# A change to a kernel

A Trainium2 kernel in raw Bass. Each change is traced through the code before it is run; then its result is given, and at the end why.

## The inputs

From the reference program:

~~~python
kernel_name = 'mk_conv_preact_d1_conv_nchw256_r4_664ca6'
_drawn_inputs = setup_inputs
def setup_inputs(seed: int=0):
    np.random.seed(seed)
    _w = jnp.asarray
    def _rec_inputs():
        import jax
        import jax.numpy as jnp
        _gk = jax.random.key(seed)
        x = -0.0003929 + 0.9999 * jax.random.normal(jax.random.fold_in(_gk, 1), (16, 64, 16, 16), jnp.float32)
        return x
    x = _rec_inputs()
    def _L0_conv_setup():
        import jax, jax.numpy as jnp
        import numpy as np
        HEADS = 8
        DIM_HEAD = 16
        DIM = 64
        HIDDEN = HEADS * DIM_HEAD
        EPS = 1e-05
        def group_norm(x, w, b, groups, eps=EPS):
            B, C, H, W = x.shape
            xg = x.reshape(B, groups, C // groups, H, W)
            mu = xg.mean(axis=(2, 3, 4), keepdims=True)
            var = xg.var(axis=(2, 3, 4), keepdims=True)
            xg = (xg - mu) * jax.lax.rsqrt(var + eps)
            x = xg.reshape(B, C, H, W)
            return x * w[None, :, None, None] + b[None, :, None, None]
        key = jax.random.key(seed)
        ks = jax.random.split(key, 4)
        B, H, W = (16, 16, 16)
        x = jax.random.normal(ks[0], (B, DIM, H, W), dtype=jnp.float32)
        qkv_w = jax.random.normal(ks[1], (3 * HIDDEN, DIM), dtype=jnp.float32) * 0.02
        qkv_b = jnp.zeros((3 * HIDDEN,), dtype=jnp.float32)
        out_w = jax.random.normal(ks[2], (DIM, HIDDEN), dtype=jnp.float32) * 0.02
        out_b = jnp.zeros((DIM,), dtype=jnp.float32)
        gn1_w = jnp.ones((DIM,), dtype=jnp.float32)
        gn1_b = jnp.zeros((DIM,), dtype=jnp.float32)
        gn2_w = jnp.ones((DIM,), dtype=jnp.float32)
        gn2_b = jnp.zeros((DIM,), dtype=jnp.float32)
        return {'x': x, 'gn1_w': gn1_w, 'gn1_b': gn1_b, 'qkv_w': qkv_w, 'qkv_b': qkv_b, 'out_w': out_w, 'out_b': out_b, 'gn2_w': gn2_w, 'gn2_b': gn2_b}
    _L0_conv_all = _L0_conv_setup()
    _L0_conv_in = {k: v for k, v in _L0_conv_all.items() if k in ('gn1_w', 'gn1_b', 'qkv_w', 'qkv_b', 'out_w', 'out_b', 'gn2_w', 'gn2_b')}
    del _L0_conv_all
    return {'x': x, 'L0_conv_gn1_w': _L0_conv_in['gn1_w'], 'L0_conv_gn1_b': _L0_conv_in['gn1_b'], 'L0_conv_qkv_w': _L0_conv_in['qkv_w'], 'L0_conv_qkv_b': _L0_conv_in['qkv_b'], 'L0_conv_out_w': _L0_conv_in['out_w'], 'L0_conv_out_b': _L0_conv_in['out_b'], 'L0_conv_gn2_w': _L0_conv_in['gn2_w'], 'L0_conv_gn2_b': _L0_conv_in['gn2_b']}
def setup_inputs(seed=0):
    import zlib
    import numpy as np
    out = dict(_drawn_inputs(seed))
    spreads = {'L0_conv_gn1_w': (1.0, 0.6),
     'L0_conv_gn1_b': (0.0, 0.507),
     'L0_conv_qkv_b': (0.0, 0.1),
     'L0_conv_out_b': (0.0, 0.1),
     'L0_conv_gn2_w': (1.0, 0.2),
     'L0_conv_gn2_b': (0.0, 0.1)}
    factors = {'L0_conv_qkv_w': 3.233}
    for name, (base, spread) in spreads.items():
        noise = np.random.default_rng([zlib.crc32(name.encode()), seed]).standard_normal(out[name].shape)
        drawn = base * np.exp(spread * noise) if base else spread * noise
        out[name] = jnp.asarray(drawn.astype(out[name].dtype))
    for name, factor in factors.items():
        out[name] = (out[name] * factor).astype(out[name].dtype)
    return out
~~~

## The kernel

This version passes the check below. Parts that the changes do not touch are left out, as marked.

~~~python
import numpy as np
import concourse.bass as bass
import concourse.mybir as mybir
from contextlib import ExitStack
F32 = mybir.dt.float32
F32R = mybir.dt.float32r
ALU = mybir.AluOpType
ACT = mybir.ActivationFunctionType
AX = mybir.AxisListType
IMAGES, CHANNELS, SIDE = 16, 64, 16
PIX = SIDE * SIDE
HEADS, DIM = 8, 16
HIDDEN = HEADS * DIM
PAIRS = IMAGES // 2
P = 2 * CHANNELS
CHUNKS = PIX // 128
BLOCKS = 2 * CHUNKS
GROUPS = 32
# ... lines 19 to 33 stand in the diff
        def sb(name, shape, dt=F32):
            return ctx.enter_context(nc.sbuf_tensor(name, shape, dt))
        def sem(name):
            return ctx.enter_context(nc.semaphore(name))
        def bank(name, shape):
            return ctx.enter_context(nc.psum_tensor(name, shape, F32))
# ... lines 40 to 46 stand in the diff
        bhigh = sb("bhigh", [P, 3 * HIDDEN], F32R)
        bsplit = sb("bsplit", [P, 3 * HIDDEN], F32R)
        ones = sb("ones", [P, 512], F32R)
        scales = sb("scales", [P, 512], F32R)
        xstat = sb("xstat", [P, PAIRS, 6])
        xmv = sb("xmv", [P, PAIRS, 2])
# ... lines 53 to 61 stand in the diff
        coef_p = sb("coef_p", [P, PAIRS])
        mean_r = sb("mean_r", [P, PAIRS])
        rest0 = sb("rest0", [P, PAIRS])
        xn = sb("xn", [P, 2, PIX])
        kmx = sb("kmx", [128, BLOCKS * HEADS])
        ek = sb("ek", [128, 2, BLOCKS * HIDDEN])
        tree = sb("tree", [128, BLOCKS * HEADS, 8])
        tree2 = sb("tree2", [128, BLOCKS * HEADS, 4])
        tree3 = sb("tree3", [128, BLOCKS * HEADS, 2])
        ks = sb("ks", [128, 2, BLOCKS * HEADS])
        rks = sb("rks", [128, BLOCKS * HEADS])
        vs = sb("vs", [128, 2, BLOCKS * HIDDEN])
        nqmax = sb("nqmax", [HIDDEN, 2, 2])
# ... lines 75 to 81 stand in the diff
        oc = sb("oc", [P, 2, PIX])
        osq = sb("osq", [P, PIX])
        ssq = sb("ssq", [P, 2])
        ve = sb("ve", [P, 2])
        orstd = sb("orstd", [P, 2])
        coef_o = sb("coef_o", [P, 2])
        skip = sb("skip", [P, PAIRS, PIX])
        res = sb("res", [P, PAIRS, PIX])
# ... lines 90 to 106 stand in the diff
        tree_step = sem("tree_step")
        ksum_ready, rks_ready, vs_ready = sem("ksum_ready"), sem("rks_ready"), sem("vs_ready")
        qmax_ready, qexp_ready, rq_ready = sem("qmax_ready"), sem("qexp_ready"), sem("rq_ready")
        ctx_done, ctxm_ready, fold_done, fold_ready = (
            sem("ctx_done"), sem("ctxm_ready"), sem("fold_done"), sem("fold_ready"))
        out_done, nb_ready = sem("out_done"), sem("nb_ready")
        ssq_ready, oc_ready, var_done = sem("ssq_ready"), sem("oc_ready"), sem("var_done")
        ve_ready, gn2_ready, coef_o_ready = sem("ve_ready"), sem("gn2_ready"), sem("coef_o_ready")
        skip_ready, res_ready = sem("skip_ready"), sem("res_ready")
        stored = sem("stored")
        def rows(image):
            return slice(image * CHANNELS, (image + 1) * CHANNELS)
# ... lines 119 to 125 stand in the diff
            if value > 0:
                eng.wait_ge(semaphore, value)
        def group_of(p):
            return next(g for g, (a, b) in enumerate(GROUPED) if p < b)
        def of(tensor, p):
            return tensor[:, p:p + 1]
        block = ctx.enter_context(nc.Block())
        @block.sync
        def _(sp):
            x_pair = x.rearrange("(p b) c n -> p (b c) n", b=2)
            o_pair = out.rearrange("(p b) c n -> p (b c) n", b=2)
            for n, (a, b) in enumerate(GROUPED):
                sp.dma_start(x_sb[:, a:b, :], x_pair[a:b].rearrange("p c n -> c p n")).then_inc(x_in[n], DMA)
            for p in range(PAIRS):
                sp.wait_ge(res_ready, p + 1)
                sp.dma_start(o_pair[p], res[:, p, :]).then_inc(stored, DMA)
# ... lines 142 to 158 stand in the diff
                r = p % 2
                pool.wait_ge(kexp_ready, p + 1)
                wait(pool, tree_step, 3 * p)
                e = ek[:, r, :].rearrange("p (g d) -> p g d", d=DIM)
                nc.gpsimd.tensor_tensor(tree[:], e[:, :, 0:8], e[:, :, 8:16], ALU.add).then_inc(tree_step, 1)
                pool.wait_ge(tree_step, 3 * p + 1)
                nc.gpsimd.tensor_tensor(tree2[:], tree[:, :, 0:4], tree[:, :, 4:8],
                                        ALU.add).then_inc(tree_step, 1)
                pool.wait_ge(tree_step, 3 * p + 2)
                wait(pool, ksum_ready, p)
                nc.gpsimd.tensor_tensor(tree3[:], tree2[:, :, 0:2], tree2[:, :, 2:4],
                                        ALU.add).then_inc(tree_step, 1)
                pool.wait_ge(tree_step, 3 * p + 3)
                wait(pool, rks_ready, p - 1)
                nc.gpsimd.tensor_tensor(ks[:, r, :], tree3[:, :, 0], tree3[:, :, 1],
                                        ALU.add).then_inc(ksum_ready, 1)
            def gn2_scale(p):
                if not there(p):
                    return
                r = p % 2
                pool.wait_ge(ve_ready, p + 1)
                wait(pool, coef_o_ready, p - 1)
                nc.gpsimd.tensor_tensor(orstd[:, r:r + 1], ve[:, r:r + 1], minus_half[:, 0:1],
                                        ALU.pow).then_inc(gn2_ready, 1)
# ... lines 183 to 203 stand in the diff
        def _(act):
            act.dma_start(par_avg[:], params).then_inc(par_in, DMA)
            act.dma_start(w_all[:, 0:3 * HIDDEN + CHANNELS], weights).then_inc(w_in, DMA)
            act.wait_ge(b_zero, 1)
            act.dma_start(brow[0:97:32, :], b_qkv).then_inc(b_in, DMA)
            act.dma_start(mats[:], matrices).then_inc(mats_in, DMA)
            act.preload_act_table(ACT.Exp)
            def bias_high():
# ... lines 212 to 225 stand in the diff
                r = p % 2
                act.wait_ge(ksub_ready, p + 1)
                nc.scalar.activation(ek[:, r, :], ek[:, r, :], ACT.Exp).then_inc(kexp_ready, 1)
            def query_exp(p):
                if not there(p):
                    return
                r = p % 2
                act.wait_ge(qmax_ready, p + 1)
                wait(act, out_done, p - 1)
                wait(act, rq_ready, p - 1)
                for image in range(2):
                    last = nc.scalar.activation(eq[:, r, image, :], q_ps[:, image, 0, :], ACT.Exp,
                                                bias=nqmax[:, r, image:image + 1],
                                                accum_out=qs[:, r, image:image + 1])
                last.then_inc(qexp_ready, 1)
            def fold_copy(p):
# ... lines 242 to 248 stand in the diff
                    last = nc.scalar.activation(fold[:, r, image, :], o_ps[r][:, folded(image)],
                                                ACT.Copy, scale=rq[:, r, image:image + 1])
                last.then_inc(fold_ready, 1)
            def squares(p):
                if not there(p):
# ... lines 254 to 257 left out
                wait(act, var_done, p - 1)
                nc.scalar.activation(osq[:], o_ps[r][:, 0:PIX], ACT.Square, bias=of(nb, r),
                                     accum_out=of(ssq, r)).then_inc(ssq_ready, 1)
            def centred(p):
                if not there(p):
                    return
                r = p % 2
# ... lines 265 to 282 stand in the diff
            fold_copy(PAIRS - 1)
            squares(PAIRS - 1)
            centred(PAIRS - 1)
        @block.tensor
        def _(pe):
            def warm_up(count, to):
                for n in range(count):
                    nc.tensor.matmul(to, ones[:, 0:128], ones[:], start=True, stop=True,
                                     skip_group_check=True)
# ... lines 292 to 311 stand in the diff
                                               xn[rows(image), r, chunk * 128:(chunk + 1) * 128],
                                               w_f[rows(image), KV], start=False, stop=(chunk == CHUNKS - 1),
                                               skip_group_check=True)
                        if chunk == CHUNKS - 1:
                            ins.then_inc(kv_done[image], 1)
            def queries(p):
                if not there(p):
# ... lines 319 to 324 stand in the diff
                for image in range(2):
                    nc.tensor.matmul(q_ps[:, image, 0, :], w_f[rows(image), Q], xn[rows(image), r, :],
                                     start=False, stop=True, skip_group_check=True).then_inc(q_done[image], 1)
            def context(p):
                if not there(p):
# ... lines 330 to 351 stand in the diff
                r = p % 2
                pe.wait_ge(fold_ready, p + 1)
                for image in range(2):
                    nc.tensor.matmul(o_ps[r][rows(image), MEAN:MEAN + 1],
                                           qs[:, r, image:image + 1].broadcast_to([HIDDEN, CHANNELS]),
                                           fold[:, r, image, CHANNELS:FOLDS], start=True, stop=True,
                                           skip_group_check=True)
            def outputs(p):
                if not there(p):
                    return
                r = p % 2
                pe.wait_ge(fold_ready, p + 1)
                pe.wait_ge(qexp_ready, p + 1)
                for image in range(2):
                    ins = nc.tensor.matmul(o_ps[r][rows(image), 0:PIX], fold[:, r, image, 0:CHANNELS],
                                           eq[:, r, image, :], start=True, stop=True, skip_group_check=True)
                ins.then_inc(out_done, 1)
            def variance(p):
                if not there(p):
                    return
# ... lines 372 to 466 stand in the diff
            def sum_output_weights():
                nc.vector.tensor_reduce(wo_sb[:, CHANNELS:FOLDS], wo_sb[:, 0:CHANNELS], AX.X,
                                        ALU.add).then_inc(wsum_step, 1)
            def mean_output_weights():
                dve.wait_ge(wsum_step, 1)
                nc.vector.tensor_scalar(wo_sb[:, CHANNELS:FOLDS], wo_sb[:, CHANNELS:FOLDS], 1.0 / IMAGE_SIZE,
                                        None, ALU.mult).then_inc(wsum_ready, 1)
            def prepare_bias():
                dve.wait_ge(bhigh_ready, 1)
                nc.vector.scalar_tensor_tensor(out=bsplit[:], in0=bhigh[:].bitcast(F32),
                                               scalar=par[:, LOW_ROW:LOW_ROW + 1], in1=brow[:],
                                               op0=ALU.mult, op1=ALU.add).then_inc(b_ready, 1)
# ... lines 479 to 485 left out
            def key_max(p):
                if not there(p):
                    return
                for image in range(2):
                    dve.wait_ge(kv_done[image], p + 1)
                wait(dve, ksub_ready, p)
                nc.vector.tensor_reduce(kmx[:], half_of(p, 0), AX.X, ALU.max).then_inc(kmax_ready, 1)
            def key_shift(p):
                if not there(p):
# ... lines 495 to 501 stand in the diff
                if not there(p):
                    return
                for image in range(2):
                    dve.wait_ge(q_done[image], p + 1)
                wait(dve, qexp_ready, p - 1)
                nc.vector.tensor_reduce(nqmax[:, p % 2, :], q_ps[:, :, 0, :], AX.X, ALU.max,
                                        negate=True).then_inc(qmax_ready, 1)
            def key_norm(p):
# ... lines 510 to 512 left out
                wait(dve, vs_ready, p)
                nc.vector.reciprocal(rks[:], ks[:, p % 2, :]).then_inc(rks_ready, 1)
            def last_key_sums():
# ... lines 516 to 518 left out
                nc.vector.tensor_reduce(ks[:, p % 2, :], ek[:, p % 2, :].rearrange("p (g d) -> p g d", d=DIM),
                                        AX.X, ALU.add).then_inc(ksum_ready, 1)
            def scale_values(p):
                if not there(p):
# ... lines 523 to 529 stand in the diff
                if not there(p):
                    return
                r = p % 2
# ... lines 533 to 546 stand in the diff
                r = p % 2
                wait(dve, obc_ready, 1)
                dve.wait_ge(out_done, p + 1)
                wait(dve, oc_ready, p - 1)
                nc.vector.tensor_tensor(of(nb, r), obc[:], o_ps[r][:, MEAN:MEAN + 1],
                                        ALU.subtract).then_inc(nb_ready, 1)
            def variance_eps(p):
                if not there(p):
                    return
                r = p % 2
                dve.wait_ge(var_done, p + 1)
                wait(dve, gn2_ready, p - 1)
                nc.vector.tensor_scalar(of(ve, r), o_ps[r][:, VAR:VAR + 1], 1.0 / PIX, EPS, ALU.mult,
                                        ALU.add).then_inc(ve_ready, 1)
            def output_scale(p):
                if not there(p):
                    return
                r = p % 2
                dve.wait_ge(gn2_ready, p + 1)
                nc.vector.tensor_scalar(of(coef_o, r), of(orstd, r), par[:, GN2_W:GN2_W + 1], None,
                                        ALU.mult).then_inc(coef_o_ready, 1)
            def finish(p):
                if not there(p):
                    return
                r = p % 2
                dve.wait_ge(coef_o_ready, p + 1)
                dve.wait_ge(oc_ready, p + 1)
                dve.wait_ge(skip_ready, p + 1)
                nc.vector.scalar_tensor_tensor(out=res[:, p, :], in0=oc[:, r, :], scalar=of(coef_o, r),
                                               in1=skip[:, p, :], op0=ALU.mult,
                                               op1=ALU.add).then_inc(res_ready, 1)
# ... lines 578 to 628 stand in the diff
            output_scale(PAIRS - 2)
            finish(PAIRS - 2)
            variance_eps(PAIRS - 1)
            output_scale(PAIRS - 1)
            finish(PAIRS - 1)
def kernel(**inputs):
    import concourse.bacc as bacc
    from concourse.bass_utils import run_bass_kernel_spmd
    arr = {k: np.ascontiguousarray(v) for k, v in inputs.items()}
    c = np.arange(P)
    names = ("gn1_w", "gn1_b", "out_b", "gn2_w", "gn2_b")
    low_row = np.where(c % 64 < 32, 0.0, -1.0).astype(np.float32)
# ... lines 641 to 648 stand in the diff
        "weights": np.concatenate([np.concatenate([arr["L0_conv_qkv_w"].T] * 2), arr["L0_conv_out_w"].T], axis=1),
        "b_qkv": np.stack([arr["L0_conv_qkv_b"]] * 4),
        "matrices": matrices,
# ... lines 652 to 659 left out
~~~

## The check

Each version is built for the chip and then run in the instruction-level simulator with its race detector on. The run must end, and the outputs must be finite and agree with the reference within bounds. A version can fail by a data race, a semaphore race, a deadlock, NaN or inf, wrong values, a read of memory that it has not written, or a refusal by the build. The simulator fills memory that was never written with NaN and refuses most reads of bytes that still belong to an earlier tile.

## Change 1, to the kernel above

~~~diff
--- before.py
+++ after.py
@@ -19,15 +19,18 @@
 GROUP_CH = CHANNELS // GROUPS
 EPS = 1e-5
 QSCALE = DIM ** -0.5
-GROUPED = ((0, 1), (1, 3), (3, 5), (5, 8))
-GN_STEPS = 6
+GROUPED = ((0, 1), (1, 2), (2, 4), (4, 8))
 DMA = 16
 GN1_W, GN1_B, OUT_B, GN2_W, GN2_B, LOW_ROW, PARAMS = range(7)
-CENTER, AVG_IMAGE, HEAD_MASK, MATRICES = range(4)
+TILE = 64
+TILES = HIDDEN // TILE
+CENTER, AVG_IMAGE, MATRICES = slice(0, P), slice(P, 2 * P), 2 * P + TILE
+HEAD_MASK = slice(2 * P, 2 * P + TILE)
 Q, KV = slice(0, HIDDEN), slice(HIDDEN, 3 * HIDDEN)
 FOLDS = CHANNELS + 1
 IMAGE_SIZE = CHANNELS * PIX
-WARM = (5, 6, 2, 2, 4)
+EARLY = 2
+WARM = (7, 3, 2, 3)
 def attention_kernel(nc, x, params, weights, b_qkv, matrices, out):
     ctx = ExitStack()
     with ctx:
@@ -40,7 +43,7 @@
         x_sb = sb("x_sb", [P, PAIRS, PIX])
         par_avg = sb("par_avg", [P, PARAMS + P])
         par, avg_group = par_avg[:, 0:PARAMS], par_avg[:, PARAMS:PARAMS + P]
-        mats = sb("mats", [P, MATRICES, P])
+        mats = sb("mats", [P, MATRICES])
         w_all = sb("w_all", [P, 3 * HIDDEN + FOLDS])
         w_f, wo_sb = w_all[:, 0:3 * HIDDEN], w_all[:, 3 * HIDDEN:]
         brow = sb("brow", [P, 3 * HIDDEN])
@@ -53,9 +56,11 @@
         dev = sb("dev", [P, PAIRS])
         dev2 = sb("dev2", [P, PAIRS])
         gvar = sb("gvar", [P, PAIRS])
-        pow_in = sb("pow_in", [P, PAIRS, 2])
-        rstd = sb("rstd", [P, PAIRS, 2])
-        minus_half = sb("minus_half", [P, 2 * PAIRS])
+        minus_mean_x = sb("minus_mean_x", [P, PAIRS])
+        scaled_mean = sb("scaled_mean", [P, PAIRS])
+        pow_in = sb("pow_in", [P, 2, PAIRS])
+        rstd = sb("rstd", [P, 2, PAIRS])
+        minus_half = sb("minus_half", [P, PAIRS])
         coef_a = sb("coef_a", [P, PAIRS])
         mean_a = sb("mean_a", [P, PAIRS])
         coef_b = sb("coef_b", [P, PAIRS])
@@ -75,7 +80,7 @@
         eq = sb("eq", [HIDDEN, 2, 2, PIX])
         qs = sb("qs", [HIDDEN, 2, 2])
         rq = sb("rq", [HIDDEN, 2, 2])
-        ctxm = sb("ctxm", [HIDDEN, 2, HIDDEN])
+        ctxm = sb("ctxm", [HIDDEN, 2, TILE])
         fold = sb("fold", [HIDDEN, 2, 2, FOLDS])
         obc = sb("obc", [P, 1])
         nb = sb("nb", [P, 2])
@@ -90,17 +95,22 @@
         kv_ps = [bank(f"kv_ps{u}", [128, 2, CHUNKS, 2, HEADS, DIM]) for u in range(2)]
         q_ps = bank("q_ps", [128, 2, 2, PIX])
         o_ps = [bank(f"o_ps{u}", [128, 512]) for u in range(2)]
-        MEAN, VAR = PIX, PIX + 1
+        MEAN, VAR = PIX + 2 * TILE, PIX + 2 * TILE + 1
+        AVG, OBC = 512 - 2 * PAIRS, 512 - 2 * PAIRS - 1
         gavg_banks = (o_ps[0], o_ps[1]) * 2
         x_in = [sem(f"x_in{n}") for n in range(len(GROUPED))]
         par_in, mats_in, w_in, b_in = (sem(n) for n in ("par_in", "mats_in", "w_in", "b_in"))
-        b_zero, ones_ready = sem("b_zero"), sem("ones_ready")
+        half_ready, b_zero, ones_ready, scales_ready = sem("half_ready"), sem("b_zero"), sem("ones_ready"), sem("scales_ready")
         w_ready, bhigh_ready, b_ready = sem("w_ready"), sem("bhigh_ready"), sem("b_ready")
         wsum_step, wsum_ready = sem("wsum_step"), sem("wsum_ready")
-        obc_done, obc_ready = sem("obc_done"), sem("obc_ready")
+        obc_ready = sem("obc_ready")
         xstat_ready, xmv_ready, gavg_done = sem("xstat_ready"), sem("xmv_ready"), sem("gavg_done")
-        gn_step, pow_ready, rstd_ready = sem("gn_step"), sem("pow_ready"), sem("rstd_ready")
-        coef_ready, xn_ready = sem("coef_ready"), sem("xn_ready")
+        dev_ready, dev2_ready, gvar_ready = sem("dev_ready"), sem("dev2_ready"), sem("gvar_ready")
+        mean_x_ready, scaled_ready = sem("mean_x_ready"), sem("scaled_ready")
+        pow_ready, rstd_ready, mean_a_ready = sem("pow_ready"), sem("rstd_ready"), sem("mean_a_ready")
+        pow0_ready, rstd0_ready, mean_r_ready = sem("pow0_ready"), sem("rstd0_ready"), sem("mean_r_ready")
+        coef_ready, rest_ready = sem("coef_ready"), sem("rest_ready")
+        xn_ready = [sem(f"xn_ready{u}") for u in range(2)]
         kv_done = [sem(f"kv_done{n}") for n in range(2)]
         q_done = [sem(f"q_done{n}") for n in range(2)]
         kmax_ready, ksub_ready, kexp_ready = sem("kmax_ready"), sem("ksub_ready"), sem("kexp_ready")
@@ -119,7 +129,7 @@
         def folded(image):
             return slice(image * FOLDS, (image + 1) * FOLDS)
         def context_of(r):
-            return o_ps[r][:, PIX:PIX + 2 * HIDDEN].rearrange("p (i d) -> p i d", i=2)
+            return o_ps[r][:, PIX:PIX + 2 * TILE].rearrange("p (i d) -> p i d", i=2)
         def there(p):
             return 0 <= p < PAIRS
         def wait(eng, semaphore, value):
@@ -142,17 +152,17 @@
             sp.wait_ge(stored, DMA * PAIRS)
         @block.gpsimd
         def _(pool):
-            nc.gpsimd.memset(brow[:], 0.0).then_inc(b_zero, 1)
-            nc.gpsimd.memset(minus_half[:], -0.5)
-            nc.gpsimd.memset(ones[:].bitcast(F32), 1.0).then_inc(ones_ready, 1)
-            nc.gpsimd.memset(scales[:].bitcast(F32), QSCALE).then_inc(ones_ready, 1)
+            nc.gpsimd.memset(minus_half[:], -0.5).then_inc(half_ready, 1)
+            nc.gpsimd.memset(scales[:].bitcast(F32), QSCALE).then_inc(scales_ready, 1)
             def group_rstd(g):
                 a, b = GROUPED[g]
                 pool.wait_ge(pow_ready, g + 1)
-                nc.gpsimd.tensor_tensor(
-                    rstd[:, a:b, :], pow_in[:, a:b, :],
-                    minus_half[:, 2 * a:2 * b].rearrange("p (a t) -> p a t", t=2),
-                    ALU.pow).then_inc(rstd_ready, 1)
+                nc.gpsimd.tensor_tensor(rstd[:, 1, a:b], pow_in[:, 1, a:b], minus_half[:, a:b],
+                                        ALU.pow).then_inc(rstd_ready, 1)
+            def residual_rstd():
+                pool.wait_ge(pow0_ready, 1)
+                nc.gpsimd.tensor_tensor(rstd[:, 0, :], pow_in[:, 0, :], minus_half[:],
+                                        ALU.pow).then_inc(rstd0_ready, 1)
             def key_sums(p):
                 if not 0 <= p < PAIRS - 1:
                     return
@@ -183,21 +193,26 @@
             def residual(p):
                 if not there(p):
                     return
-                pool.wait_ge(coef_ready, group_of(p) + 1)
+                pool.wait_ge(rest_ready, 1)
                 nc.gpsimd.tensor_scalar(skip[:, p, :], x_sb[:, p, :], of(coef_p, p), of(rest0, p),
                                         ALU.mult, ALU.add).then_inc(skip_ready, 1)
-            pool.wait_ge(par_in, DMA)
+            pool.wait_ge(half_ready, 1)
             group_rstd(0)
             group_rstd(1)
+            key_sums(0)
             group_rstd(2)
-            key_sums(0)
+            key_sums(1)
             group_rstd(3)
-            for i in range(1, PAIRS):
-                residual(i - 1)
+            residual_rstd()
+            key_sums(2)
+            for i in range(3, PAIRS):
+                residual(i - 3)
                 gn2_scale(i - 3)
                 key_sums(i)
+            residual(PAIRS - 3)
+            gn2_scale(PAIRS - 3)
+            residual(PAIRS - 2)
             residual(PAIRS - 1)
-            gn2_scale(PAIRS - 3)
             gn2_scale(PAIRS - 2)
             gn2_scale(PAIRS - 1)
         @block.scalar
@@ -212,14 +227,14 @@
                 act.wait_ge(b_in, DMA)
                 nc.scalar.activation(bhigh[:], brow[:], ACT.Copy).then_inc(bhigh_ready, 1)
             def affine(p):
-                if not there(p):
+                if not EARLY <= p < PAIRS:
                     return
                 act.wait_ge(coef_ready, group_of(p) + 1)
                 for image in range(2):
                     wait(act, kv_done[image], p - 1)
                     wait(act, q_done[image], p - 1)
                 nc.scalar.activation(xn[:, p % 2, :], x_sb[:, p, :], ACT.Identity, bias=of(coef_b, p),
-                                     scale=of(coef_a, p)).then_inc(xn_ready, 1)
+                                     scale=of(coef_a, p)).then_inc(xn_ready[p % 2], 1)
             def key_exp(p):
                 if not there(p):
                     return
@@ -242,7 +257,7 @@
                 if not there(p):
                     return
                 r = p % 2
-                act.wait_ge(fold_done, p + 1)
+                act.wait_ge(fold_done, 2 * TILES * (p + 1))
                 act.wait_ge(rq_ready, p + 1)
                 wait(act, out_done, p - 1)
                 for image in range(2):
@@ -265,18 +280,16 @@
                 wait(act, res_ready, p - 1)
                 nc.scalar.activation(oc[:, r, :], o_ps[r][:, 0:PIX], ACT.Identity,
                                      bias=of(nb, r)).then_inc(oc_ready, 1)
-            affine(0)
             bias_high()
-            affine(1)
             key_exp(0)
             query_exp(0)
             for i in range(1, PAIRS):
                 affine(i + 1)
+                fold_copy(i - 2)
                 key_exp(i)
-                fold_copy(i - 2)
-                query_exp(i)
                 squares(i - 2)
                 centred(i - 2)
+                query_exp(i)
             fold_copy(PAIRS - 2)
             squares(PAIRS - 2)
             centred(PAIRS - 2)
@@ -292,20 +305,36 @@
             def group_average(g):
                 a, b = GROUPED[g]
                 pe.wait_ge(xmv_ready, g + 1)
-                wait(pe, coef_ready, g - 1)
-                nc.tensor.matmul(gavg_banks[g][:, 0:2 * (b - a)], avg_group,
-                                 xmv[:, a:b, :], start=True, stop=True).then_inc(gavg_done, 1)
-            def keys_values(p):
-                if not there(p):
-                    return
-                r = p % 2
-                pe.wait_ge(xn_ready, p + 1)
+                wait(pe, pow_ready, g - 1)
+                ins = nc.tensor.matmul(gavg_banks[g][:, AVG:AVG + 2 * (b - a)], avg_group,
+                                       xmv[:, a:b, :], start=True, stop=True, skip_group_check=True)
+                if g == 2:
+                    pe.wait_ge(mats_in, DMA)
+                    ins = nc.tensor.matmul(gavg_banks[g][:, OBC:OBC + 1], mats[:, CENTER],
+                                           par[:, OUT_B:OUT_B + 1], start=True, stop=True,
+                                           skip_group_check=True)
+                ins.then_inc(gavg_done, 1)
+            def first_bias():
+                pe.wait_ge(b_in, DMA)
+                for image in range(2):
+                    one = slice(image * CHANNELS, image * CHANNELS + 32)
+                    nc.tensor.matmul(kv_ps[0][:, image, :, :, :, :], ones[one, 0:128].bitcast(F32),
+                                     brow[one, KV].unsqueeze(1).broadcast_to([32, CHUNKS, 2 * HIDDEN]),
+                                     start=True, stop=False, skip_group_check=True)
+            def bias(p):
+                r = p % 2
                 wait(pe, vs_ready, p - 1)
+                pe.wait_ge(b_ready, 1)
                 for image in range(2):
                     nc.tensor.matmul(kv_ps[r][:, image, :, :, :, :], ones[rows(image), 0:128],
                                      bsplit[rows(image), KV].unsqueeze(1).broadcast_to(
                                          [CHANNELS, CHUNKS, 2 * HIDDEN]),
                                      start=True, stop=False, skip_group_check=True)
+            def keys_values(p):
+                if not there(p):
+                    return
+                r = p % 2
+                pe.wait_ge(xn_ready[r], p // 2 + 1)
                 for chunk in range(CHUNKS):
                     for image in range(2):
                         ins = nc.tensor.matmul(kv_ps[r][:, image, chunk, :, :, :],
@@ -319,6 +348,9 @@
                     return
                 r = p % 2
                 wait(pe, qexp_ready, p)
+                pe.wait_ge(b_ready, 1)
+                pe.wait_ge(w_ready, 1)
+                pe.wait_ge(scales_ready, 1)
                 for image in range(2):
                     nc.tensor.matmul(q_ps[:, image, 0, :], bsplit[rows(image), Q], scales[rows(image), 0:PIX],
                                      start=True, stop=False, skip_group_check=True)
@@ -330,22 +362,32 @@
                     return
                 r = p % 2
                 pe.wait_ge(vs_ready, p + 1)
-                wait(pe, oc_ready, p - 1)
-                wait(pe, coef_ready, p + 3 if p < 2 else 0)
-                for blk in range(BLOCKS):
-                    image, chunk = divmod(blk, CHUNKS)
-                    cols = slice(blk * HIDDEN, (blk + 1) * HIDDEN)
-                    ins = nc.tensor.matmul(context_of(r)[:, image, :], vs[:, r, cols], ek[:, r, cols],
-                                           start=(blk == 0), stop=(chunk == CHUNKS - 1), skip_group_check=True)
-                ins.then_inc(ctx_done, 1)
+                wait(pe, ve_ready, p - 1)
+                if p < 2:
+                    pe.wait_ge(pow_ready, p + 3)
+                    pe.wait_ge(obc_ready, 1)
+                for image in range(2):
+                    for chunk in range(CHUNKS):
+                        for t in range(TILES):
+                            part = slice(t * TILE, (t + 1) * TILE)
+                            blk = (image * CHUNKS + chunk) * HIDDEN
+                            cols = slice(blk + t * TILE, blk + (t + 1) * TILE)
+                            ins = nc.tensor.matmul(context_of(r)[part, image, :], vs[:, r, cols], ek[:, r, cols],
+                                                   start=(image == 0 and chunk == 0), stop=(chunk == CHUNKS - 1),
+                                                   skip_group_check=True)
+                            if image == 1 and chunk == CHUNKS - 1:
+                                ins.then_inc(ctx_done, 1)
             def folds(p):
                 if not there(p):
                     return
                 pe.wait_ge(ctxm_ready, p + 1)
-                for image in range(2):
-                    ins = nc.tensor.matmul(o_ps[p % 2][:, folded(image)], ctxm[:, image, :], wo_sb,
-                                           start=(image == 0), stop=True, skip_group_check=True)
-                ins.then_inc(fold_done, 1)
+                wait(pe, wsum_ready, 1)
+                for image in range(2):
+                    for t in range(TILES):
+                        part = slice(t * TILE, (t + 1) * TILE)
+                        nc.tensor.matmul(o_ps[p % 2][part, folded(image)], ctxm[part, image, :], wo_sb[part, :],
+                                         start=(image == 0), stop=True,
+                                         skip_group_check=True).then_inc(fold_done, 1)
             def means(p):
                 if not there(p):
                     return
@@ -372,95 +414,100 @@
                 r = p % 2
                 pe.wait_ge(ssq_ready, p + 1)
                 pe.wait_ge(oc_ready, p + 1)
-                nc.tensor.matmul(o_ps[r][:, VAR:VAR + 1], mats[:, AVG_IMAGE, :], of(ssq, r),
+                nc.tensor.matmul(o_ps[r][:, VAR:VAR + 1], mats[:, AVG_IMAGE], of(ssq, r),
                                  start=True, stop=True, skip_group_check=True).then_inc(var_done, 1)
             early = kv_ps[1][:, 0, :, :, :, :]
-            pe.wait_ge(ones_ready, 2)
+            pe.wait_ge(ones_ready, 1)
             warm_up(WARM[0], early)
             pe.wait_ge(par_in, DMA)
             group_average(0)
+            first_bias()
             warm_up(WARM[1], early)
             group_average(1)
-            pe.wait_ge(w_ready, 1)
-            pe.wait_ge(b_ready, 1)
+            pe.wait_ge(w_in, DMA)
             keys_values(0)
             queries(0)
+            warm_up(WARM[2], early)
+            bias(1)
+            keys_values(1)
+            warm_up(WARM[3], o_ps[1][:])
             group_average(2)
-            warm_up(WARM[2], early)
-            keys_values(1)
-            group_average(3)
-            pe.wait_ge(mats_in, DMA)
-            pe.wait_ge(coef_ready, 3)
-            nc.tensor.matmul(o_ps[0][:, 0:1], mats[:, CENTER, :], par[:, OUT_B:OUT_B + 1],
-                             start=True, stop=True).then_inc(obc_done, 1)
-            pe.wait_ge(obc_ready, 1)
-            warm_up(WARM[4], o_ps[0][:])
-            pe.wait_ge(wsum_ready, 1)
-            for i in range(1, PAIRS):
-                queries(i)
+            for i in range(1, PAIRS + 1):
+                if i < PAIRS:
+                    queries(i)
+                if i == 2:
+                    group_average(3)
                 folds(i - 2)
                 means(i - 2)
                 outputs(i - 2)
-                keys_values(i + 1)
+                if i + 1 < PAIRS:
+                    bias(i + 1)
+                    keys_values(i + 1)
+                variance(i - 2)
                 context(i - 1)
-                variance(i - 2)
-            folds(PAIRS - 2)
-            means(PAIRS - 2)
-            outputs(PAIRS - 2)
-            context(PAIRS - 1)
-            variance(PAIRS - 2)
             folds(PAIRS - 1)
             means(PAIRS - 1)
             outputs(PAIRS - 1)
             variance(PAIRS - 1)
         @block.vector
         def _(dve):
-            def raw_stats(g):
-                a, b = GROUPED[g]
-                dve.wait_ge(x_in[g], DMA)
-                for p in range(a, b):
-                    nc.vector.bn_stats(xstat[:, p, :], x_sb[:, p, :]).then_inc(xstat_ready, 1)
+            nc.vector.memset(ones[:].bitcast(F32), 1.0).then_inc(ones_ready, 1)
+            nc.vector.memset(brow[:], 0.0).then_inc(b_zero, 1)
+            def raw_stats(p):
+                dve.wait_ge(x_in[group_of(p)], DMA)
+                nc.vector.bn_stats(xstat[:, p, :], x_sb[:, p, :]).then_inc(xstat_ready, 1)
             def channel_moments(g):
                 a, b = GROUPED[g]
                 for p in range(a, b):
                     dve.wait_ge(xstat_ready, p + 1)
                     ins = nc.vector.bn_aggr(xmv[:, p, :], xstat[:, p, :])
                 ins.then_inc(xmv_ready, 1)
-            def averages_of(g):
-                a, b = GROUPED[g]
-                return gavg_banks[g][:, 0:2 * (b - a)].rearrange("p (a t) -> p a t", t=2)
             def group_variance(g):
                 a, b = GROUPED[g]
-                avg, s = averages_of(g), GN_STEPS * g
+                avg = gavg_banks[g][:, AVG:AVG + 2 * (b - a)].rearrange("p (a t) -> p a t", t=2)
                 dve.wait_ge(gavg_done, g + 1)
                 nc.vector.tensor_tensor(dev[:, a:b], xmv[:, a:b, 0], avg[:, :, 0],
-                                        ALU.subtract).then_inc(gn_step, 1)
-                dve.wait_ge(gn_step, s + 1)
-                nc.vector.tensor_tensor(dev2[:, a:b], dev[:, a:b], dev[:, a:b], ALU.mult).then_inc(gn_step, 1)
-                dve.wait_ge(gn_step, s + 2)
-                nc.vector.tensor_tensor(gvar[:, a:b], dev2[:, a:b], avg[:, :, 1], ALU.add).then_inc(gn_step, 1)
-                dve.wait_ge(gn_step, s + 3)
-                nc.vector.tensor_scalar(pow_in[:, a:b, 0], gvar[:, a:b], EPS, None, ALU.add)
-                nc.vector.tensor_scalar(pow_in[:, a:b, 1], gvar[:, a:b], 1.0 + EPS, EPS * EPS,
+                                        ALU.subtract).then_inc(dev_ready, 1)
+                nc.vector.tensor_scalar(minus_mean_x[:, a:b], avg[:, :, 0], -1.0, None,
+                                        ALU.mult).then_inc(mean_x_ready, 1)
+                dve.wait_ge(dev_ready, g + 1)
+                nc.vector.tensor_tensor(dev2[:, a:b], dev[:, a:b], dev[:, a:b],
+                                        ALU.mult).then_inc(dev2_ready, 1)
+                dve.wait_ge(mean_x_ready, g + 1)
+                dve.wait_ge(par_in, DMA)
+                nc.vector.tensor_scalar(scaled_mean[:, a:b], minus_mean_x[:, a:b], par[:, GN1_W:GN1_W + 1],
+                                        None, ALU.mult).then_inc(scaled_ready, 1)
+                dve.wait_ge(dev2_ready, g + 1)
+                nc.vector.tensor_tensor(gvar[:, a:b], dev2[:, a:b], avg[:, :, 1],
+                                        ALU.add).then_inc(gvar_ready, 1)
+                dve.wait_ge(gvar_ready, g + 1)
+                nc.vector.tensor_scalar(pow_in[:, 1, a:b], gvar[:, a:b], 1.0 + EPS, EPS * EPS,
                                         ALU.mult, ALU.add).then_inc(pow_ready, 1)
             def group_coefficients(g):
                 a, b = GROUPED[g]
-                avg, s = averages_of(g), GN_STEPS * g
                 dve.wait_ge(rstd_ready, g + 1)
-                dve.wait_ge(par_in, DMA)
-                nc.vector.tensor_scalar(coef_a[:, a:b], rstd[:, a:b, 1], par[:, GN1_W:GN1_W + 1], None,
-                                        ALU.mult).then_inc(gn_step, 1)
-                nc.vector.tensor_scalar(coef_p[:, a:b], rstd[:, a:b, 0], 1.0, None, ALU.add)
-                nc.vector.tensor_tensor(mean_r[:, a:b], rstd[:, a:b, 0], avg[:, :, 0],
-                                        ALU.mult).then_inc(gn_step, 1)
-                dve.wait_ge(gn_step, s + 5)
-                nc.vector.tensor_tensor(mean_a[:, a:b], coef_a[:, a:b], avg[:, :, 0],
-                                        ALU.mult).then_inc(gn_step, 1)
-                nc.vector.tensor_scalar(rest0[:, a:b], mean_r[:, a:b], -1.0, par[:, GN2_B:GN2_B + 1],
-                                        ALU.mult, ALU.add)
-                dve.wait_ge(gn_step, s + 6)
-                nc.vector.tensor_scalar(coef_b[:, a:b], mean_a[:, a:b], -1.0, par[:, GN1_B:GN1_B + 1],
-                                        ALU.mult, ALU.add).then_inc(coef_ready, 1)
+                dve.wait_ge(scaled_ready, g + 1)
+                nc.vector.tensor_tensor(mean_a[:, a:b], rstd[:, 1, a:b], scaled_mean[:, a:b],
+                                        ALU.mult).then_inc(mean_a_ready, 1)
+                nc.vector.tensor_scalar(coef_a[:, a:b], rstd[:, 1, a:b], par[:, GN1_W:GN1_W + 1], None,
+                                        ALU.mult)
+                dve.wait_ge(mean_a_ready, g + 1)
+                nc.vector.tensor_scalar(coef_b[:, a:b], mean_a[:, a:b], par[:, GN1_B:GN1_B + 1], None,
+                                        ALU.add).then_inc(coef_ready, 1)
+            def residual_variance():
+                nc.vector.tensor_scalar(pow_in[:, 0, :], gvar[:], EPS, None, ALU.add).then_inc(pow0_ready, 1)
+            def residual_coefficients():
+                dve.wait_ge(rstd0_ready, 1)
+                nc.vector.tensor_tensor(mean_r[:], rstd[:, 0, :], minus_mean_x[:],
+                                        ALU.mult).then_inc(mean_r_ready, 1)
+                nc.vector.tensor_scalar(coef_p[:], rstd[:, 0, :], 1.0, None, ALU.add)
+                dve.wait_ge(mean_r_ready, 1)
+                nc.vector.tensor_scalar(rest0[:], mean_r[:], par[:, GN2_B:GN2_B + 1], None,
+                                        ALU.add).then_inc(rest_ready, 1)
+            def affine(p):
+                dve.wait_ge(coef_ready, group_of(p) + 1)
+                nc.vector.tensor_scalar(xn[:, p, :], x_sb[:, p, :], of(coef_a, p), of(coef_b, p), ALU.mult,
+                                        ALU.add).then_inc(xn_ready[p], 1)
             def prepare_weights():
                 dve.wait_ge(w_in, DMA)
                 nc.vector.tensor_scalar(w_f[:, Q], w_f[:, Q], QSCALE, None, ALU.mult).then_inc(w_ready, 1)
@@ -495,7 +542,7 @@
                     return
                 r = p % 2
                 dve.wait_ge(kmax_ready, p + 1)
-                wait(dve, ctx_done, p - 1)
+                wait(dve, ctx_done, TILES * (p - 1))
                 nc.vector.tensor_tensor(per_head(ek[:, r, :]), half_of(p, 0), spread(kmx[:]),
                                         ALU.subtract).then_inc(ksub_ready, 1)
             def query_max(p):
@@ -523,7 +570,7 @@
                     return
                 r = p % 2
                 dve.wait_ge(rks_ready, p + 1)
-                wait(dve, ctx_done, p - 1)
+                wait(dve, ctx_done, TILES * (p - 1))
                 nc.vector.tensor_tensor(per_head(vs[:, r, :]), half_of(p, 1), spread(rks[:]),
                                         ALU.mult).then_inc(vs_ready, 1)
             def mask_context(p):
@@ -533,14 +580,14 @@
                 dve.wait_ge(qexp_ready, p + 1)
                 wait(dve, fold_ready, p - 1)
                 nc.vector.reciprocal(rq[:, r, :], qs[:, r, :]).then_inc(rq_ready, 1)
-                dve.wait_ge(ctx_done, p + 1)
-                wait(dve, fold_done, p)
+                dve.wait_ge(ctx_done, TILES * (p + 1))
+                wait(dve, fold_done, 2 * TILES * p)
                 nc.vector.tensor_tensor(ctxm[:], context_of(r),
-                                        mats[:, HEAD_MASK, :].unsqueeze(1).broadcast_to([P, 2, HIDDEN]),
+                                        mats[:, HEAD_MASK].unsqueeze(1).broadcast_to([P, 2, TILE]),
                                         ALU.mult).then_inc(ctxm_ready, 1)
             def output_bias():
-                dve.wait_ge(obc_done, 1)
-                nc.vector.tensor_copy(obc[:], o_ps[0][:, 0:1]).then_inc(obc_ready, 1)
+                dve.wait_ge(gavg_done, 3)
+                nc.vector.tensor_copy(obc[:], gavg_banks[2][:, OBC:OBC + 1]).then_inc(obc_ready, 1)
             def minus_mean(p):
                 if not there(p):
                     return
@@ -578,51 +625,63 @@
             raw_stats(0)
             channel_moments(0)
             group_variance(0)
-            prepare_weights()
             raw_stats(1)
             channel_moments(1)
             group_coefficients(0)
+            affine(0)
             group_variance(1)
-            sum_output_weights()
+            prepare_weights()
             prepare_bias()
-            mean_output_weights()
+            key_max(0)
             group_coefficients(1)
-            raw_stats(2)
-            channel_moments(2)
-            key_max(0)
-            group_variance(2)
+            affine(1)
             key_shift(0)
             query_max(0)
-            group_coefficients(2)
+            raw_stats(2)
             raw_stats(3)
-            channel_moments(3)
+            channel_moments(2)
             key_max(1)
+            group_variance(2)
             output_bias()
             key_shift(1)
             key_norm(0)
-            group_variance(3)
+            group_coefficients(2)
             scale_values(0)
             query_max(1)
-            group_coefficients(3)
+            sum_output_weights()
+            for p in range(4, PAIRS):
+                raw_stats(p)
+            channel_moments(3)
+            mean_output_weights()
             for i in range(2, PAIRS):
                 key_max(i)
+                if i == 2:
+                    group_variance(3)
+                    residual_variance()
+                variance_eps(i - 3)
                 mask_context(i - 2)
                 key_shift(i)
                 key_norm(i - 1)
-                variance_eps(i - 3)
                 scale_values(i - 1)
+                if i == 2:
+                    group_coefficients(3)
+                minus_mean(i - 2)
                 query_max(i)
-                minus_mean(i - 2)
-                output_scale(i - 3)
-                finish(i - 3)
-            mask_context(PAIRS - 2)
+                if i == 2:
+                    residual_coefficients()
+                if i < PAIRS - 1:
+                    output_scale(i - 3)
+                    finish(i - 3)
             last_key_sums()
             variance_eps(PAIRS - 3)
             key_norm(PAIRS - 1)
             scale_values(PAIRS - 1)
+            mask_context(PAIRS - 2)
+            output_scale(PAIRS - 4)
+            finish(PAIRS - 4)
             minus_mean(PAIRS - 2)
+            mask_context(PAIRS - 1)
             output_scale(PAIRS - 3)
-            mask_context(PAIRS - 1)
             finish(PAIRS - 3)
             variance_eps(PAIRS - 2)
             minus_mean(PAIRS - 1)
@@ -641,8 +700,8 @@
     params = np.stack([np.concatenate([arr["L0_conv_" + n]] * 2) for n in names] + [low_row], axis=1)
     group = (c[:, None] // GROUP_CH == c[None, :] // GROUP_CH) / GROUP_CH
     image = (c[:, None] // CHANNELS == c[None, :] // CHANNELS) / CHANNELS
-    heads = c[:, None] // DIM == c[None, :] // DIM
-    matrices = np.stack([np.eye(P) - image, image, heads], axis=1).astype(np.float32)
+    heads = c[:, None] % TILE // DIM == c[None, :TILE] // DIM
+    matrices = np.concatenate([np.eye(P) - image, image, heads], axis=1).astype(np.float32)
     data = {
         "x": arr["x"].reshape(IMAGES, CHANNELS, PIX),
         "params": np.concatenate([params, group.astype(np.float32)], axis=1),
~~~

### Trace

1. Hunks in the diff's order:
   - Constants: `GROUPED` regrouped, `TILE`=64, `TILES`=2, `mats` flattened to 2·128+64 = 320 columns.
   - SBUF: `minus_mean_x` and `scaled_mean` added, `pow_in`/`rstd` now [P,2,PAIRS], `ctxm` narrowed to 64.
   - PSUM: `MEAN`/`VAR` at 384/385, `AVG`=496, `OBC`=495; contexts at 256:384.
   - Semaphores: `gn_step` split up, `xn_ready` made a pair, `obc_done` removed.
   - Pool: memsets moved, rstd split, loop reordered.
   - ACT: affine only from pair 2, order changed.
   - PE: bias split off, context and folds tiled by 64, order changed.
   - DVE: memsets, two affines, finer group-norm steps, new order.
   - Host: mask and matrices reshaped.

2. PSUM layout. `kv_ps` takes 4 banks, `q_ps` 2, `o_ps` 2: eight in all. Group 3 covers 4 pairs, so 8 columns, 496:504. Group 2 uses 496:500 plus 495. All lie inside the 512-column bank and clear of 384/385.

3. Startup memory. `ones` and `brow` come from DVE; PE waits `ones_ready` 1, and ACT waits `b_zero` before the bias DMA. `scales` is covered by `pe.wait_ge(scales_ready, 1)`, and `minus_half` by `half_ready`. Pool's dropped `par_in` wait guarded no Pool read of `par`; DVE now waits `par_in` in `group_variance`. DVE's `HEAD_MASK` read needs `mats_in`: `output_bias` waits `gavg_done` 3, which PE raises only after `pe.wait_ge(mats_in, DMA)`.

4. `first_bias`: the slices are partitions 0:32 and 64:96. `brow[0:97:32]` receives the bias on 0, 32, 64 and 96, the rest being zero, so each sum contains the bias exactly once. It waits `b_in`. Operands are fp32 on both sides, with 2·256 = 512 output columns. Each image has its own bank, so the row tiles do not share one. `keys_values(0)` then adds with start=False, and no other start reaches those banks in between: the warm-ups go to `kv_ps[1]` or, later, `o_ps[1]`.

5. Does `warm_up(WARM[3], o_ps[1][:])` overwrite averages still being read? `group_variance(1)` reads `o_ps[1]`. The warm-up follows `keys_values(1)`, which waits `xn_ready[1]` ≥ 1, raised by DVE `affine(1)` after `coef_ready` 2, hence after rstd 2 and pow 2. Those reads are finished. `group_average(2)` in `o_ps[0]` waits pow 1; `group_average(3)` in `o_ps[1]` waits pow 2.

6. In group 2 both matmuls use start=True. The second clears written-bits but not data, as the Trainium skill's PSUM page states, and nothing accumulates there. The increment is on the later matmul, and matmuls complete in program order. `context(0)` then waits pow 3 and `obc_ready`; `context(1)` waits pow 4. Both averages and the bias column are read before reuse.

7. `xn_ready[0]` is raised by DVE for pair 0 and ACT for pair 2. Can ACT's increment satisfy the wait for 1? ACT `affine(2)` waits `kv_done` ≥ 1 on both images, after `keys_values(0)` had passed that wait. Pair 3 waits `kv_done` 2 likewise. Values for pairs 2 and 7 are 2 and 4, matching `p // 2 + 1`.

8. Context tiling. For image 0, chunk 0, t=0 starts on partitions 0:64 and t=1 on 64:128: separate quadrants. Image 1 uses other columns with cleared bits, so its first chunk overwrites and its second adds. `ctx_done` gains 2 per pair: `mask_context(0)` waits 2 and pair 7 waits 16; key reuse at p=2 waits 2, completion of pair 0. The mask c%64//16 against column//16 keeps exactly the head blocks lost by dropping the off-diagonal halves.

9. Folds: K=64, M=64, 65 columns, four increments per pair. `fold_copy(0)` waits 4 and pair 7 waits 32; `mask_context(p)` waits 4p. Image 0 starts both halves and image 1 overwrites cleared columns 65:130. The two halves are different row tiles in one bank. Can they collide? The PSUM page measures a collision for one bank × quadrant; these outputs lie in quadrants 0-1 and 2-3. The AWS sentence quoted there is stricter, naming the bank. This stays a small risk.

10. `context` now waits `ve_ready` p-1 instead of `oc_ready`. Context(2) therefore follows `variance_eps(0)`, which follows `var_done`, itself behind `ssq_ready` and `oc_ready`. Squares needed `nb`, so the `MEAN` read is finished too. This is stronger than the old wait, covering every reader of the bank.

11. Group-norm arithmetic: dev, dev2, gvar and pow are chained by g+1 waits; `minus_mean_x` and `scaled_mean` likewise. coef_b = gn1_b − rstd·mean·w; rest0 = gn2_b − rstd0·mean; signs agree with the old code. `coef_a` and `coef_p` have no increment, but later ops on the FIFO DVE carry `coef_ready` and `rest_ready`. `residual_variance` reads all of `gvar` after the wait for `gvar_ready` 4.

12. Weights. PE reads `w_f` KV after `w_in` while DVE scales only the Q columns; queries wait `w_ready`. Column 64 of `wo_sb` is guarded by `wsum_ready` in folds. The removed global waits are thus replaced.

13. Deadlock, early part. DVE `key_norm(0)` needs Pool `key_sums(0)`, which sits before `group_rstd(2)`; ACT `key_exp(0)` needs only `key_shift(0)`. ACT `affine(2)` needs coef 3, which DVE reaches after `key_norm(0)`. Pool `key_sums(1)` needs `key_exp(1)`, following `affine(2)`; `key_shift(1)` is already issued. At i=2, `group_variance(3)` needs `group_average(3)`, behind `queries(2)`, behind `query_exp(1)`, all available. `group_coefficients(3)` then gets rstd 4.

14. Middle, i=4: PE `variance(2)` needs `minus_mean(2)`, which follows `scale_values(3)`; that needs Pool `key_sums(3)`, behind `gn2_scale(0)` and DVE's `variance_eps(0)` of i=3. PE `keys_values(5)` needs ACT's first op and `vs_ready` 4. No cycle appears.

15. Last: at i=7 `finish(4)` is skipped; `centred(5)` needs `res_ready` 4, finished at i=6. Afterwards `mask_context(6)` needs ctx 14, then `finish(4)` releases `centred(6)`. `minus_mean(6)` precedes `mask_context(7)`, so PE passes `variance(6)` and reaches `context(7)`, giving ctx 16. `gn2_scale(5)` needs coef_o 4, already there. The queue drains.

16. The riskiest new access is the pair of tiled fold matmuls sharing a bank, closed by their disjoint quadrants; next is the early `o_ps` sharing, closed by pow 3/4 and `obc_ready`. No printed line yields a fault, so a pass is forecast.

Verdict before the run: it passes the check (chance of passing: 82 in 100).

### Result

The version passed the check. It also gave the right result on a Trainium2 chip.

## Why change 1 passed

A near version failed with a data race:

~~~text
RaceCondition: Single-core race (core 0)
READ(minus_half) without proper synchronization with prior op WRITE(minus_half) which is Pool instruction #5, but this READ is only synchronized with Pool instructions through #4.
Prior Instruction I-75 :  PL Memset out=[dt.float32@minus_half_set:[[8, 128], [1, 8]]] mode=Const constant=3204448256 
Current Instruction I-79 :  PL TensorTensor wait:S[pow_ready]>=1 out=[dt.float32@rstd_set+8:[[16, 128], [1, 1]]] in=[dt.float32@pow_in_set+8:[[16, 128], [1, 1]], dt.float32@minus_half_set:[[8, 128], [1, 1]]] op=AluOpType.pow  update:S[rstd_ready]++1
~~~

From that version to this one:

~~~diff
--- before.py
+++ after.py
@@ -101,5 +101,5 @@
         x_in = [sem(f"x_in{n}") for n in range(len(GROUPED))]
         par_in, mats_in, w_in, b_in = (sem(n) for n in ("par_in", "mats_in", "w_in", "b_in"))
-        b_zero, ones_ready, scales_ready = sem("b_zero"), sem("ones_ready"), sem("scales_ready")
+        half_ready, b_zero, ones_ready, scales_ready = sem("half_ready"), sem("b_zero"), sem("ones_ready"), sem("scales_ready")
         w_ready, bhigh_ready, b_ready = sem("w_ready"), sem("bhigh_ready"), sem("b_ready")
         wsum_step, wsum_ready = sem("wsum_step"), sem("wsum_ready")
@@ -153,5 +153,5 @@
         @block.gpsimd
         def _(pool):
-            nc.gpsimd.memset(minus_half[:], -0.5)
+            nc.gpsimd.memset(minus_half[:], -0.5).then_inc(half_ready, 1)
             nc.gpsimd.memset(scales[:].bitcast(F32), QSCALE).then_inc(scales_ready, 1)
             def group_rstd(g):
@@ -197,5 +197,5 @@
                 nc.gpsimd.tensor_scalar(skip[:, p, :], x_sb[:, p, :], of(coef_p, p), of(rest0, p),
                                         ALU.mult, ALU.add).then_inc(skip_ready, 1)
-            pool.wait_ge(par_in, DMA)
+            pool.wait_ge(half_ready, 1)
             group_rstd(0)
             group_rstd(1)
~~~

The easiest place to break is Pool's first use of `minus_half`. Pool writes it with `nc.gpsimd.memset(minus_half[:], -0.5).then_inc(half_ready, 1)` and reads it in `group_rstd(0)`. `pool.wait_ge(half_ready, 1)` stands between them, so the read follows the completed memset.

The near version's memset had no increment, and its wait was `pool.wait_ge(par_in, DMA)`, which a DMA issued by ACT satisfies. Its message names that pair: the memset is Pool instruction #5, the TensorTensor with `S[pow_ready]>=1` reads it, and that read is "only synchronized with Pool instructions through #4". The `pow_ready` wait did not help, because nothing on its way had waited for instruction #5; `scales_ready` is waited on only later, in `queries`.

The deciding rule is the checker's, from the message: issue order on Pool does not order two Pool instructions. The Trainium skill's GPSIMD page agrees in part, asking for a wait where a different core wrote the partitions. Both operands here start at partition 0, so each core likely reads its own bytes; the near version on a chip is not run.

In the starting kernel the unmarked memset was followed by Pool memsets raising `ones_ready`, which PE awaited before the averages that lead to `pow_ready`.

The trace in hindsight. Step 3 decided it with "`minus_half` by `half_ready`", though in half a line and without saying that Pool's issue order alone would not do. It also rightly found that the dropped `par_in` wait protected no Pool read.

No step's conclusion proves false here, but the last clause of step 8 is false as worded: dropping the off-diagonal halves loses no head block, and the mask keeps the eight 16-by-16 head blocks that lie in the two diagonal halves.

The result settles for this run the doubt left in step 9 about two fold tiles in one bank, since the chip gave the right values; it also bears out the deadlock walks of steps 13 to 15. Step 10's "Squares needed `nb`" rests on waits in left-out lines, and so do the `key_norm` dependences on Pool's sums in steps 13 and 14. Step 16 ranked the fold tiles as the riskiest access; the near version shows the shorter gap was at `minus_half`.

To carry over. When a memset and its reader are both on Pool and other memsets or waits move away, check that a semaphore raised by that memset, or by a later Pool compute instruction, is awaited on the path to the read, or that an explicit Pool drain stands between them.
